# Low-half split of the FFN hidden activations moved from the vector engine's stream to GpSimd's in both FFN phases

A Trainium2 kernel in raw Bass, reviewed for correctness before it was run.

## The reference

~~~python
import numpy as np
import jax
import jax.numpy as jnp
def _softmax(x, axis=-1):
    return jax.nn.softmax(x, axis=axis)
def _gelu(x):
    return jax.nn.gelu(x, approximate=True)
def _silu(x):
    return jax.nn.silu(x)
def _sigmoid(x):
    return jax.nn.sigmoid(x)
def _layernorm(x, axis=-1, eps=1e-05):
    m = jnp.mean(x, axis=axis, keepdims=True)
    v = jnp.var(x, axis=axis, keepdims=True)
    return (x - m) / jnp.sqrt(v + eps)
def _scatter_add(tgt, idx, src, axis=0):
    return tgt.at[idx].add(src)
def _segment_sum(src, seg, n):
    return jax.ops.segment_sum(src, seg, n)
kernel_name = 'mk_macaron_d1_jaxref_r4_7d5bcb'
def setup_inputs(seed: int=0):
    np.random.seed(seed)
    _w = jnp.asarray
    def _L0_attn_setup():
        import jax, jax.numpy as jnp
        import numpy as np
        LOCAL_RADIUS = 127
        TOKENS_PER_BLOCK = 16
        NEG = -1000000000.0
        def _concat_3_blocks(x):
            p = jnp.pad(x, [(0, 0), (1, 1), (0, 0), (0, 0), (0, 0)])
            return jnp.concatenate([p[:, :-2], p[:, 1:-1], p[:, 2:]], axis=2)
        def _softmax_with_extra_logit(x, axis=-1):
            m = jnp.maximum(jax.lax.stop_gradient(x.max(axis, keepdims=True)), 0)
            unnorm = jnp.exp(x - m)
            denom = unnorm.sum(axis, keepdims=True) + jnp.exp(-m)
            return unnorm / denom
        key = jax.random.key(seed)
        ks = jax.random.split(key, 5)
        B, L, D, H, dh = (2, 1024, 256, 16, 64)
        return {'x': jax.random.normal(ks[0], (B, L, D), jnp.float32), 'Wq': jax.random.normal(ks[1], (D, H, dh), jnp.float32) * 0.02, 'Wk': jax.random.normal(ks[2], (D, H, dh), jnp.float32) * 0.02, 'Wv': jax.random.normal(ks[3], (D, H, dh), jnp.float32) * 0.02, 'Wo': jax.random.normal(ks[4], (H, dh, D), jnp.float32) * 0.02}
    _L0_attn_in = _L0_attn_setup()
    def _L0_ffn_setup():
        import jax, jax.numpy as jnp
        import numpy as np
        EPS = 1e-08
        def _ternary_linear(x, w):
            alpha = jnp.mean(jnp.abs(w))
            w_t = jnp.sign(w) * (jnp.abs(w) > 0.5 * alpha).astype(w.dtype)
            w_q = w + jax.lax.stop_gradient(w_t - w)
            d = x.shape[-1]
            rms = jnp.sqrt(jnp.sum(x * x, axis=-1, keepdims=True)) / jnp.sqrt(jnp.asarray(d, x.dtype))
            x_norm = x / (rms + EPS)
            return jnp.einsum('bsd,fd->bsf', x_norm, w_q)
        key = jax.random.key(seed)
        k1, k2, k3 = jax.random.split(key, 3)
        d_model, d_ff = (256, 1024)
        B, S = (4, 1024)
        x = jax.random.normal(k1, (B, S, d_model), dtype=jnp.float32)
        w_up = jax.random.normal(k2, (d_ff, d_model), dtype=jnp.float32) * 0.02
        w_down = jax.random.normal(k3, (d_model, d_ff), dtype=jnp.float32) * 0.02
        return {'x': x, 'w_up': w_up, 'w_down': w_down}
    _L0_ffn_in = _L0_ffn_setup()
    _d = {'L0_attn_x': _L0_attn_in['x'], 'L0_attn_Wq': _L0_attn_in['Wq'], 'L0_attn_Wk': _L0_attn_in['Wk'], 'L0_attn_Wv': _L0_attn_in['Wv'], 'L0_attn_Wo': _L0_attn_in['Wo'], 'L0_ffn_w_up': _L0_ffn_in['w_up'], 'L0_ffn_w_down': _L0_ffn_in['w_down']}
    _x0 = _d['L0_attn_x']
    _d['L0_attn_x'] = jax.random.normal(jax.random.fold_in(jax.random.key(seed), 1), (4, 2048, 256), dtype=_x0.dtype)
    del _x0
    return _d
def reference(L0_attn_x, L0_attn_Wq, L0_attn_Wk, L0_attn_Wv, L0_attn_Wo, L0_ffn_w_up, L0_ffn_w_down):
    def _L0_attn_ref(x, Wq, Wk, Wv, Wo):
        import jax, jax.numpy as jnp
        import numpy as np
        LOCAL_RADIUS = 127
        TOKENS_PER_BLOCK = 16
        NEG = -1000000000.0
        def _concat_3_blocks(x):
            p = jnp.pad(x, [(0, 0), (1, 1), (0, 0), (0, 0), (0, 0)])
            return jnp.concatenate([p[:, :-2], p[:, 1:-1], p[:, 2:]], axis=2)
        def _softmax_with_extra_logit(x, axis=-1):
            m = jnp.maximum(jax.lax.stop_gradient(x.max(axis, keepdims=True)), 0)
            unnorm = jnp.exp(x - m)
            denom = unnorm.sum(axis, keepdims=True) + jnp.exp(-m)
            return unnorm / denom
        B, L, D = x.shape
        H, dh = (Wq.shape[1], Wq.shape[2])
        bl = LOCAL_RADIUS + 1
        nb = L // bl
        G = L // TOKENS_PER_BLOCK
        q = jnp.einsum('bld,dhk->blhk', x, Wq) / jnp.sqrt(jnp.asarray(dh, x.dtype))
        k = jnp.einsum('bld,dhk->blhk', x, Wk)
        v = jnp.einsum('bld,dhk->blhk', x, Wv)
        block_ids = jnp.arange(L) // TOKENS_PER_BLOCK
        one_hot = jax.nn.one_hot(block_ids, G, dtype=x.dtype)
        g = jnp.einsum('bld,lg->bgd', x, one_hot)
        side_k = jnp.einsum('bgd,dhk->bghk', g, Wk)
        side_v = jnp.einsum('bgd,dhk->bghk', g, Wv)
        qb = q.reshape(B, nb, bl, H, dh)
        kb = _concat_3_blocks(k.reshape(B, nb, bl, H, dh))
        vb = _concat_3_blocks(v.reshape(B, nb, bl, H, dh))
        k_cat = jnp.concatenate([kb, jnp.broadcast_to(side_k[:, None], (B, nb, G, H, dh))], axis=2)
        v_cat = jnp.concatenate([vb, jnp.broadcast_to(side_v[:, None], (B, nb, G, H, dh))], axis=2)
        logits = jnp.einsum('bnqhd,bnkhd->bnhqk', qb, k_cat)
        q_idx = jnp.arange(bl)[:, None]
        k_idx = jnp.arange(3 * bl)[None, :]
        rel = k_idx - bl - q_idx
        b_idx = jnp.arange(nb)[:, None, None]
        k_pos = (b_idx - 1) * bl + k_idx
        valid = (jnp.abs(rel) <= LOCAL_RADIUS) & (k_pos >= 0) & (k_pos < L)
        local_bias = jnp.where(valid, 0.0, NEG).astype(logits.dtype)
        side_bias = jnp.zeros((nb, bl, G), logits.dtype)
        bias = jnp.concatenate([local_bias, side_bias], axis=-1)
        logits = logits + bias[None, :, None]
        probs = _softmax_with_extra_logit(logits, axis=-1)
        y = jnp.einsum('bnhqk,bnkhd->bnqhd', probs, v_cat)
        y = y.reshape(B, L, H, dh)
        return jnp.einsum('blhk,hkd->bld', y, Wo)
    def _L0_ffn_ref(x, w_up, w_down):
        import jax, jax.numpy as jnp
        import numpy as np
        EPS = 1e-08
        def _ternary_linear(x, w):
            alpha = jnp.mean(jnp.abs(w))
            w_t = jnp.sign(w) * (jnp.abs(w) > 0.5 * alpha).astype(w.dtype)
            w_q = w + jax.lax.stop_gradient(w_t - w)
            d = x.shape[-1]
            rms = jnp.sqrt(jnp.sum(x * x, axis=-1, keepdims=True)) / jnp.sqrt(jnp.asarray(d, x.dtype))
            x_norm = x / (rms + EPS)
            return jnp.einsum('bsd,fd->bsf', x_norm, w_q)
        h = jax.nn.gelu(_ternary_linear(x, w_up), approximate=False)
        return _ternary_linear(h, w_down)
    x = L0_attn_x
    x = x + 0.5 * _L0_ffn_ref(_layernorm(x, axis=-1), L0_ffn_w_up, L0_ffn_w_down)
    x = x + _L0_attn_ref(_layernorm(x, axis=-1), L0_attn_Wq, L0_attn_Wk, L0_attn_Wv, L0_attn_Wo)
    x = x + 0.5 * _L0_ffn_ref(_layernorm(x, axis=-1), L0_ffn_w_up, L0_ffn_w_down)
    return x
_drawn_inputs = setup_inputs
def setup_inputs(seed=0):
    import zlib
    import numpy as np
    out = dict(_drawn_inputs(seed))
    spreads = {}
    factors = {'L0_attn_Wq': 2.959, 'L0_attn_Wk': 3.139}
    for name, (base, spread) in spreads.items():
        noise = np.random.default_rng([zlib.crc32(name.encode()), seed]).standard_normal(out[name].shape)
        drawn = base * np.exp(spread * noise) if base else spread * noise
        out[name] = jnp.asarray(drawn.astype(out[name].dtype))
    for name, factor in factors.items():
        out[name] = (out[name] * factor).astype(out[name].dtype)
    return out
~~~

## The kernel before

This version passed the check below.

Parts that the change does not touch are left out, as marked.

~~~python
import concourse.bass as bass
import numpy as np
from concourse import mybir
from contextlib import ExitStack
F32 = mybir.dt.float32
F16 = mybir.dt.float16
BF16 = mybir.dt.bfloat16
I32 = mybir.dt.int32
U16 = mybir.dt.uint16
ALU = mybir.AluOpType
ACT = mybir.ActivationFunctionType
AX_X = mybir.AxisListType.X
AX_XY = mybir.AxisListType.XY
RMAX = bass.bass_isa.ReduceOp.max
RADD = bass.bass_isa.ReduceOp.add
P = 128
D = 256
KD = D // P
FF = 1024
NF = FF // P
H, DH = 16, 64
HD = H * DH
NPAIR = H // 2
BATCH, SEQ = 4, 2048
NBLK = BATCH * SEQ // P
BLK_PER_BATCH = SEQ // P
TB = 4
TOK = TB * P
NTILE = NBLK // TB
GROUP = 16
GPB = P // GROUP
LN_EPS = 1e-5
RMS_EPS = 1e-8
NEG = -1.0e30
FRONT, BEHIND = 1, 3
HI, LO = 0, 1
INNER, FIRST, LAST = 0, 1, 2
LEFT, SIDE_TILE, OWN, RIGHT = range(4)
PRELOADED = 2
class Persistent:
    def __init__(self, nc, ctx):
        def sb(name, shape, dt):
            return ctx.enter_context(nc.sbuf_tensor(name, shape, dt))
        self.x = sb("x_resident", [P, FRONT + NBLK + BEHIND, D], F32)
        self.w_up = sb("w_up_ternary_T", [P, KD, FF], F16)
        self.w_down = sb("w_down_ternary_T", [P, NF, D], F16)
# ... lines 47 to 60 left out
def prepare(nc, w, x_in, wq, wk, wv, wo, w_up, w_down):
    with ExitStack() as ctx:
        def sb(name, shape, dt):
            return ctx.enter_context(nc.sbuf_tensor(name, shape, dt))
        def sem(name):
            return ctx.enter_context(nc.semaphore(name))
# ... lines 67 to 80 left out
        turned = [ctx.enter_context(nc.psum_tensor(f"turned{i}", [P, 4, P], F16)) for i in range(2)]
# ... lines 82 to 92 left out
        def _(sp):
# ... lines 94 to 104 left out
            sp.wait_ge(x_loaded, 16)
        @block.gpsimd
        def _(pool):
            for t in (w.ident32, w.ident16, w.mask):
                nc.gpsimd.memset(t[:], 0.0).then_inc(pool_step, 1)
            nc.gpsimd.memset(w.group16[:], 1.0).then_inc(pool_step, 1)
            pool.wait_ge(pool_step, 4)
            for t in (w.ident32, w.ident16):
                nc.gpsimd.affine_select(out=t[:], in_=t[:], compare_op=ALU.not_equal, fill=1.0, base=0,
                                        pattern=[[-1, P]], channel_multiplier=1).then_inc(consts_ready, 1)
            nc.gpsimd.affine_select(out=w.group16[:], in_=w.group16[:], compare_op=ALU.is_ge, fill=0.0,
                                    base=0, pattern=[[-GROUP, GPB]], channel_multiplier=1).then_inc(pool_step, 1)
            pool.wait_ge(pool_step, 5)
            nc.gpsimd.affine_select(out=w.group16[:], in_=w.group16[:], compare_op=ALU.is_ge, fill=0.0,
                                    base=GROUP - 1, pattern=[[GROUP, GPB]],
                                    channel_multiplier=-1).then_inc(consts_ready, 1)
            for tile, sign in ((0, -1), (2, 1), (4, 1), (5, -1)):
                outer = w.mask[:, tile * P:(tile + 1) * P]
                nc.gpsimd.affine_select(out=outer, in_=outer, compare_op=ALU.is_gt, fill=NEG, base=0,
                                        pattern=[[-sign, P]], channel_multiplier=sign).then_inc(consts_ready, 1)
            pool.wait_ge(absum_ready, 2)
            nc.gpsimd.partition_all_reduce(absum_all[:], absum[:], P, RADD).then_inc(absum_everywhere, 1)
            pool.wait_ge(wmax_ready, 4)
            nc.gpsimd.partition_all_reduce(wmax_all[:], wmax[:], P, RMAX).then_inc(wmax_everywhere, 1)
        @block.vector
        def _(dve):
# ... lines 131 to 135 left out
            nc.vector.memset(w.x[:, 0, :], 0.0)
            nc.vector.memset(w.x[:, FRONT + NBLK:, :], 0.0)
            nc.vector.memset(w.g[:, :, :, BATCH * P:], 0.0)
            dve.wait_ge(up_loaded, 16)
# ... lines 140 to 149 left out
            for n, (src, dst) in enumerate(((raw_up, tern_up), (raw_down, tern_down))):
# ... lines 151 to 153 left out
                nc.vector.scalar_tensor_tensor(out=flat_out, in0=flat_in, scalar=thr[:, n:n + 1], in1=positive[:],
                                               op0=ALU.is_gt, op1=ALU.subtract).then_inc(tern_ready, 1)
                dve.wait_ge(tern_ready, n + 1)
            for n in range(4):
# ... lines 158 to 170 left out
            for n, dst in enumerate([*w.wqkv, w.wo]):
                flat = dst[:].rearrange("p s a b -> p s (a b)")
                dve.wait_ge(high_ready, n + 1)
                nc.vector.scalar_tensor_tensor(out=flat[:, LO], in0=raw[n][:], scalar=inv2[:, n:n + 1],
                                               in1=flat[:, HI], op0=ALU.mult, op1=ALU.subtract)
        @block.tensor
        def _(pe):
            pe.wait_ge(consts_ready, 7)
            for n in range(8):
                pe.wait_ge(tern_ready, 1 + n // 4)
                if n >= 2:
                    pe.wait_ge(turn_copied, n - 1)
                for j in range(4):
                    m = (4 * n + j) % 16
                    if n < 4:
                        k, f = divmod(m, NF)
                        src = tern_up[:, f, k * P:(k + 1) * P]
                    else:
                        f, k = divmod(m, KD)
                        src = tern_down[:, k, f * P:(f + 1) * P]
                    last = nc.tensor.transpose(turned[n % 2][:, j, :], src, w.ident16[:])
                last.then_inc(turn_done, 1)
        @block.scalar
        def _(act):
            up = w.w_up[:].rearrange("p k f -> p (k f)")
            down = w.w_down[:].rearrange("p f d -> p (f d)")
            for n in range(8):
                act.wait_ge(turn_done, n + 1)
                dst = (up if n < 4 else down)[:, (n % 4) * 512:(n % 4 + 1) * 512]
                nc.scalar.activation(dst, turned[n % 2][:].rearrange("p a b -> p (a b)"),
                                     ACT.Copy).then_inc(turn_copied, 1)
            act.wait_ge(inv2_ready, 1)
            for n, dst in enumerate([*w.wqkv, w.wo]):
                nc.scalar.activation(dst[:, HI].rearrange("p a b -> p (a b)"), raw[n][:], ACT.Copy,
                                     scale=inv2[:, n:n + 1]).then_inc(high_ready, 1)
def ffn_phase(nc, w, x_in=None, out=None):
    first = x_in is not None
    tag = "a" if first else "c"
    LAG, RING_H = 3, 4
    with ExitStack() as ctx:
        def sb(name, shape, dt):
            return ctx.enter_context(nc.sbuf_tensor(f"{name}_{tag}", shape, dt))
        def psum(name, shape, dt=F32):
            return ctx.enter_context(nc.psum_tensor(f"{name}_{tag}", shape, dt))
        def sem(name):
            return ctx.enter_context(nc.semaphore(f"{name}_{tag}"))
        stats = sb("stats", [P, TB, 6], F32)
        mv = sb("mean_var", [P, TB, 2], F32)
        pow_in = sb("pow_in", [P, 2, TB], F32)
        pow_exp = sb("pow_exp", [P, 3, TB], F32)
        pow_out = sb("pow_out", [P, 2, TB], F32)
        rms_eps = sb("rms_eps", [P, TB], F32)
        rms = sb("rms", [P, TB], F32)
        in_scale = sb("in_scale", [P, TB], F32)
        xn = [sb(f"x_normed{b}", [P, 2, D], F32) for b in range(2)]
        xt = [[sb(f"xT{s}{b}", [P, KD, 2 * P], F16) for b in range(2)] for s in "hl"]
        h = [sb(f"h{b}", [P, FF], F32) for b in range(2)]
        h_parts = [[sb(f"h{s}{b}", [P, FF], F16) for b in range(RING_H)] for s in "hl"]
        hT = [[sb(f"hT{s}{b}", [P, NF, P], F16) for b in range(RING_H)] for s in "hl"]
        squares = sb("squares", [P, FF], F32)
        ms = [sb(f"mean_square{b}", [P, TB], F32) for b in range(2)]
        h_rms = sb("h_rms", [P, TB], F32)
        h_rms_eps = sb("h_rms_eps", [P, TB], F32)
        out_scale = sb("out_scale", [P, TB], F32)
        stats2 = sb("stats2", [P, TB, 6], F32)
        mv2 = sb("mean_var2", [P, TB, 2], F32)
        var_eps2 = sb("var_eps2", [P, TB], F32)
        rstd2 = sb("rstd2", [P, TB], F32)
        xn2 = [sb(f"x_normed2{b}", [P, 2, D], F32) for b in range(2)]
        group32 = sb("group_one_hot32", [P, GPB], F32)
        xT_ps = psum("xT_ps", [P, KD, 2 * P])
        h_ps = [psum(f"h_ps{b}", [P, FF]) for b in range(2)]
        y_ps = psum("y_ps", [P, TB, D])
        g_ps = psum("g_ps", [P, KD, TB * GPB])
        x_loaded = [sem(f"x_loaded{b}") for b in range(8)] if first else []
        const_ready, group_ready = sem("const_ready"), sem("group_ready")
        dve_step = sem("dve_step")
        var_ready, rstd_ready, xn_ready = sem("var_ready"), sem("rstd_ready"), sem("xn_ready")
        turned, xhi_ready, xlo_ready = sem("turned"), sem("xhi_ready"), sem("xlo_ready")
        up_done, gelu_done, hhi_ready, hlo_ready = sem("up_done"), sem("gelu_done"), sem("hhi_ready"), sem("hlo_ready")
        h_turned = [[sem(f"h{s}_turned{b}") for b in range(RING_H)] for s in "hl"]
        sq_done, rms_step, h_rms_step = sem("sq_done"), sem("rms_step"), sem("h_rms_step")
        h_rms_ready, down_done, y_added = sem("h_rms_ready"), sem("down_done"), sem("y_added")
        var2_ready, rstd2_ready, xn2_ready = sem("var2_ready"), sem("rstd2_ready"), sem("xn2_ready")
        side_done, g_copied, stored = sem("side_done"), sem("g_copied"), sem("stored")
        block = ctx.enter_context(nc.Block())
        STEPS = range(NBLK + (9 if first else 4))
        @block.sync
        def _(sp):
            if first:
                src = x_in.rearrange("b (n p) d -> p (b n) d", p=P)
                def load(n):
                    sp.dma_start(w.x[:, FRONT + n:FRONT + n + 1, :], src[:, n:n + 1, :]).then_inc(x_loaded[n % 8], 16)
            def turn_h(n, s, ready):
                sp.wait_ge(ready, n + 1)
                if n >= RING_H and s == HI:
                    sp.wait_ge(down_done, n - RING_H + 1)
                sp.dma_start_transpose(hT[s][n % RING_H][:], h_parts[s][n % RING_H][:]).then_inc(h_turned[s][n % RING_H], 16)
            if out is not None:
                dst = out.rearrange("b (n p) d -> p (b n) d", p=P)
                def store(n):
                    sp.wait_ge(y_added, n + 1)
                    sp.dma_start(dst[:, n:n + 1, :], w.x[:, FRONT + n:FRONT + n + 1, :]).then_inc(stored, 16)
            ahead = PRELOADED * TB + 4
            if first:
                for n in range(PRELOADED * TB, ahead):
                    load(n)
            for n in range(NBLK):
                turn_h(n, HI, hhi_ready)
                turn_h(n, LO, hlo_ready)
                if first and n + ahead < NBLK:
                    load(n + ahead)
                if out is not None and n >= 6:
                    store(n - 6)
            if out is not None:
                for n in range(NBLK - 6, NBLK):
                    store(n)
                sp.wait_ge(stored, 16 * NBLK)
            for s in (HI, LO):
                for b in range(RING_H):
                    sp.wait_ge(h_turned[s][b], 16 * (NBLK // RING_H))
        @block.gpsimd
        def _(pool):
            nc.gpsimd.memset(pow_exp[:, 0], -0.5).then_inc(const_ready, 1)
            nc.gpsimd.memset(pow_exp[:, 1:], 0.5).then_inc(const_ready, 1)
            pool.wait_ge(const_ready, 2)
            def rstd(t):
                pool.wait_ge(var_ready, t + 1)
                nc.gpsimd.tensor_tensor(pow_out[:], pow_in[:], pow_exp[:, 1:], ALU.pow).then_inc(rms_step, 1)
                pool.wait_ge(rms_step, 2 * t + 1)
                nc.gpsimd.tensor_scalar(rms_eps[:], pow_out[:, 0], RMS_EPS, None, ALU.mult).then_inc(rms_step, 1)
                pool.wait_ge(rms_step, 2 * t + 2)
                nc.gpsimd.tensor_tensor(rms[:], rms_eps[:], pow_out[:, 1], ALU.add).then_inc(rstd_ready, 1)
            def hidden_rms(t):
                pool.wait_ge(sq_done, TB * t + TB)
                nc.gpsimd.tensor_tensor(h_rms[:], ms[t % 2][:], pow_exp[:, 1], ALU.pow).then_inc(h_rms_step, 1)
                pool.wait_ge(h_rms_step, t + 1)
                nc.gpsimd.tensor_scalar(h_rms_eps[:], h_rms[:], 2 * RMS_EPS, None, ALU.add).then_inc(h_rms_ready, 1)
            def rstd_second(t):
                pool.wait_ge(var2_ready, t + 1)
                nc.gpsimd.tensor_tensor(rstd2[:], var_eps2[:], pow_exp[:, 0], ALU.pow).then_inc(rstd2_ready, 1)
            rstd(0)
            for t in range(NTILE + 1):
                if t >= 1:
                    hidden_rms(t - 1)
                if t + 1 < NTILE:
                    rstd(t + 1)
                if first and t >= 1:
                    rstd_second(t - 1)
        @block.vector
        def _(dve):
            done = [0]
            def step_of(ins):
                done[0] += 1
                ins.then_inc(dve_step, 1)
                dve.wait_ge(dve_step, done[0])
            def normalise_begin(t):
                if first and t >= PRELOADED:
                    for n in range(TB * t, TB * t + TB):
                        dve.wait_ge(x_loaded[n % 8], (n // 8) * 16)
                for c in range(TB):
                    last = nc.vector.bn_stats(stats[:, c], w.block(TB * t + c))
                step_of(last)
                for c in range(TB):
                    last = nc.vector.bn_aggr(mv[:, c], stats[:, c])
                step_of(last)
                nc.vector.tensor_scalar(pow_in[:, 0], mv[:, :, 1], LN_EPS, None, ALU.add)
                nc.vector.tensor_scalar(pow_in[:, 1], mv[:, :, 1], 0.0, None, ALU.max).then_inc(var_ready, 1)
            def normalise_end(p):
                t, half = divmod(p, 2)
                if half == 0:
                    dve.wait_ge(rstd_ready, t + 1)
                    step_of(nc.vector.reciprocal(in_scale[:], rms[:]))
                if p >= 2:
                    dve.wait_ge(turned, p - 1)
                for c in (2 * half, 2 * half + 1):
                    nc.vector.tensor_scalar(xn[half][:, c % 2], w.block(TB * t + c), mv[:, c, 0:1], in_scale[:, c:c + 1],
                                            ALU.subtract, ALU.mult).then_inc(xn_ready, 1)
            def x_lo(p):
                dve.wait_ge(xhi_ready, p + 1)
                nc.vector.tensor_tensor(xt[LO][p % 2][:], xT_ps[:], xt[HI][p % 2][:], ALU.subtract).then_inc(xlo_ready, 1)
            def h_lo(n):
                dve.wait_ge(hhi_ready, n + 1)
                if n >= RING_H:
                    dve.wait_ge(h_turned[LO][n % RING_H], 16 * (n // RING_H))
                nc.vector.tensor_tensor(h_parts[LO][n % RING_H][:], h[n % 2][:], h_parts[HI][n % RING_H][:],
                                        ALU.subtract).then_inc(hlo_ready, 1)
            def output_scale(t):
                dve.wait_ge(h_rms_ready, t + 1)
                if t >= 1:
                    dve.wait_ge(y_added, TB * t)
                step_of(nc.vector.reciprocal(out_scale[:], h_rms_eps[:]))
            def add_output(n):
                dve.wait_ge(down_done, n // 2 * 2 + 2)
                nc.vector.scalar_tensor_tensor(out=w.block(n), in0=y_ps[:, n % TB], scalar=out_scale[:, n % TB:n % TB + 1],
                                               in1=w.block(n), op0=ALU.mult, op1=ALU.add).then_inc(y_added, 1)
            def second_begin(t):
                dve.wait_ge(y_added, TB * t + TB)
                for c in range(TB):
                    last = nc.vector.bn_stats(stats2[:, c], w.block(TB * t + c))
                step_of(last)
                for c in range(TB):
                    last = nc.vector.bn_aggr(mv2[:, c], stats2[:, c])
                step_of(last)
                nc.vector.tensor_scalar(var_eps2[:], mv2[:, :, 1], LN_EPS, None, ALU.add).then_inc(var2_ready, 1)
            def second_end(p):
                t, half = divmod(p, 2)
                if half == 0:
                    dve.wait_ge(rstd2_ready, t + 1)
                if p >= 2:
                    dve.wait_ge(side_done, p - 1)
                for c in (2 * half, 2 * half + 1):
                    nc.vector.tensor_scalar(xn2[half][:, c % 2], w.block(TB * t + c), mv2[:, c, 0:1], rstd2[:, c:c + 1],
                                            ALU.subtract, ALU.mult).then_inc(xn2_ready, 1)
            def side_split(t):
                dve.wait_ge(side_done, 2 * t + 2)
                at = slice(t * TB * GPB, (t + 1) * TB * GPB)
                step_of(nc.vector.tensor_copy(w.g[:, :, HI, at], g_ps[:]))
                nc.vector.tensor_tensor(w.g[:, :, LO, at], g_ps[:], w.g[:, :, HI, at],
                                        ALU.subtract).then_inc(g_copied, 1)
            nc.vector.tensor_copy(group32[:], w.group16[:]).then_inc(group_ready, 1)
            normalise_begin(0)
            normalise_end(0)
            normalise_end(1)
            x_lo(0)
            for n in STEPS:
                t, i = divmod(n, TB)
                more = t + 1 < NTILE
                behind = 1 <= t <= NTILE
                earlier = first and 2 <= t < NTILE + 2
                if i == 0:
                    if more:
                        normalise_begin(t + 1)
                    if t < NTILE:
                        x_lo(2 * t + 1)
                    if first and t >= 3:
                        side_split(t - 3)
                if i == 1:
                    if behind:
                        output_scale(t - 1)
                        add_output(TB * (t - 1))
                        add_output(TB * (t - 1) + 1)
                    if more:
                        normalise_end(2 * (t + 1))
                    if earlier:
                        second_end(2 * (t - 2))
                if i == 2:
                    if more:
                        normalise_end(2 * (t + 1) + 1)
                    if earlier:
                        second_end(2 * (t - 2) + 1)
                if i == 3:
                    if behind:
                        add_output(TB * (t - 1) + 2)
                        add_output(TB * (t - 1) + 3)
                    if more:
                        x_lo(2 * (t + 1))
                    if first and behind:
                        second_begin(t - 1)
                if n < NBLK:
                    h_lo(n)
        @block.tensor
        def _(pe):
            def turn(p):
                if p >= 1:
                    pe.wait_ge(xlo_ready, p)
                for c in range(2):
                    pe.wait_ge(xn_ready, 2 * p + c + 1)
                    for k in range(KD):
                        last = nc.tensor.transpose(xT_ps[:, k, c * P:(c + 1) * P], xn[p % 2][:, c, k * P:(k + 1) * P],
                                                   w.ident32[:])
                last.then_inc(turned, 1)
            def up(n):
                pe.wait_ge(xlo_ready, n // 2 + 1)
                if n >= 2:
                    pe.wait_ge(gelu_done, n - 1)
                tok = slice((n % 2) * P, (n % 2) * P + P)
                for half in range(2):
                    f = slice(half * (FF // 2), (half + 1) * (FF // 2))
                    for k in range(KD):
                        for s in (HI, LO):
                            last = nc.tensor.matmul(h_ps[n % 2][:, f], xt[s][(n // 2) % 2][:, k, tok], w.w_up[:, k, f],
                                                    start=(k == 0 and s == HI), stop=(k == KD - 1 and s == LO))
                last.then_inc(up_done, 1)
            def down(n):
                if n >= TB:
                    pe.wait_ge(y_added, n // 2 * 2 - TB + 2)
                for s in (HI, LO):
                    pe.wait_ge(h_turned[s][n % RING_H], 16 * (n // RING_H + 1))
                    for f in range(NF):
                        last = nc.tensor.matmul(y_ps[:, n % TB], hT[s][n % RING_H][:, f], w.w_down[:, f],
                                                start=(s == HI and f == 0), stop=(s == LO and f == NF - 1))
                last.then_inc(down_done, 1)
            def side(p):
                t, half = divmod(p, 2)
                pe.wait_ge(xn2_ready, 2 * p + 2)
                if half == 0 and t >= 1:
                    pe.wait_ge(g_copied, t)
                for k in range(KD):
                    for c in (2 * half, 2 * half + 1):
                        last = nc.tensor.matmul(g_ps[:, k, c * GPB:(c + 1) * GPB], xn2[half][:, c % 2, k * P:(k + 1) * P],
                                                group32[:], start=True, stop=True)
                last.then_inc(side_done, 1)
            pe.wait_ge(group_ready, 1)
            turn(0)
            for n in STEPS:
                t, i = divmod(n, TB)
                if n < NBLK:
                    up(n)
                if n == 0:
                    turn(1)
                if 0 <= n - LAG < NBLK:
                    down(n - LAG)
                if i >= 2 and t + 1 < NTILE:
                    turn(2 * (t + 1) + i - 2)
                if first and i >= 2 and 2 <= t < NTILE + 2:
                    side(2 * (t - 2) + i - 2)
        @block.scalar
        def _(act):
            def x_hi(p):
                act.wait_ge(turned, p + 1)
                if p >= 2:
                    act.wait_ge(up_done, 2 * p - 2)
                nc.scalar.activation(xt[HI][p % 2][:], xT_ps[:], ACT.Copy).then_inc(xhi_ready, 1)
            def hidden(n):
                act.wait_ge(up_done, n + 1)
                if n >= 2:
                    act.wait_ge(hlo_ready, n - 1)
                nc.scalar.activation(h[n % 2][:], h_ps[n % 2][:], ACT.Gelu).then_inc(gelu_done, 1)
                act.wait_ge(gelu_done, n + 1)
                if n >= RING_H:
                    act.wait_ge(h_turned[HI][n % RING_H], 16 * (n // RING_H))
                nc.scalar.activation(h_parts[HI][n % RING_H][:], h[n % 2][:], ACT.Copy).then_inc(hhi_ready, 1)
                t, c = divmod(n, TB)
                if n >= 1:
                    act.wait_ge(sq_done, n)
                nc.scalar.activation(squares[:], h[n % 2][:], ACT.Square, scale=2.0 * FF ** -0.5,
                                     accum_out=ms[t % 2][:, c:c + 1]).then_inc(sq_done, 1)
            x_hi(0)
            for n in STEPS:
                t, i = divmod(n, TB)
                if n < NBLK:
                    hidden(n)
                if n == 0:
                    x_hi(1)
                if i >= 2 and t + 1 < NTILE:
                    x_hi(2 * (t + 1) + i - 2)
def attention_phase(nc, w):
    V1, Q0, XTR, Q1, K0, YT1, K1, OUTP, YT0, V0 = PLAIN = range(10)
    SK0, SK1, SV0, SV1 = range(10, 14)
    FIRST_ORDER = [SK1, V1, Q0, XTR, Q1, SV1, K0, YT1, K1, OUTP, YT0, V0]
    LAST_ORDER = [V1, Q0, XTR, Q1, K0, YT1, K1, SK0, OUTP, YT0, V0, SV0]
    SIDE_LAST, RIGHT_FIRST, OWN_FIRST = ORDERS = ((LEFT, OWN, RIGHT, SIDE_TILE), (RIGHT, LEFT, OWN, SIDE_TILE),
                                                  (OWN, RIGHT, LEFT, SIDE_TILE))
    MASK_OF = {SIDE_LAST: 0, RIGHT_FIRST: 4, OWN_FIRST: 3}
    PIECES = [[(V1, 0)], [(V1, 1)], [(Q0, 0)], [(Q0, 1)], [(XTR, 0), (Q1, 0)], [(Q1, 1)], [(K0, 0)], [(K0, 1), (YT1, 0)],
              [(K1, 0)], [(K1, 1)], [(OUTP, 0)], [(OUTP, 1)], [(OUTP, 2)], [(OUTP, 3)],
              [(YT0, 0), (V0, 0)], [(V0, 1)]]
    XTR_SLOT = 4
    FIRST_SIDE = {0: SK1, 5: SV1}
    LAST_SIDE = {9: SK0, 15: SV0}
    TURNS = (XTR, YT1, YT0)
    KEYS, QUERIES, VALUES = (K0, K1, SK0, SK1), (Q0, Q1), (V0, V1, SV0, SV1)
    SECOND = (K1, Q1, V1, SK1, SV1, YT1)
    N_PIECES = {k: 1 if k in TURNS else 4 if k == OUTP else 2 for k in range(14)}
    NI = len(PLAIN)
    RING = 4
    SIDE = RING
    U = RING * H
    ROUNDS = BLK_PER_BATCH // RING
    STATS_SLOT, NORM_SLOT = 12, 14
    SCORE_AHEAD, EXP_AHEAD, SPLIT_AHEAD, TURN_AHEAD, PV_LAG = 4, 3, 2, 1, 3
    NBUF = 4
    NPARTS = 6
    CLEARED = 1 + NBUF + NPARTS + 1 + 3
    CAST_BY_DVE = 3
    PRE = [(XTR, 0), (K0, 0), (K1, 0), (XTR, 1), (V0, 0), (V1, 0), (K0, 1), (K1, 1), (V0, 1), (Q0, 0), (Q1, 0),
           (SV0, 0), (SK0, 0)]
    PRE_ORDER = [kind for kind, _ in PRE]
    PRE_ITEMS = len(PRE)
    with ExitStack() as ctx:
        def sb(name, shape, dt):
            return ctx.enter_context(nc.sbuf_tensor(name, shape, dt))
        def psum(name, shape, dt=F32):
            return ctx.enter_context(nc.psum_tensor(name, shape, dt))
        def sem(name):
            return ctx.enter_context(nc.semaphore(name))
        stats = sb("b_stats", [P, 6], F32)
        mv = sb("b_mean_var", [P, 2], F32)
        var_eps = sb("b_var_eps", [P, 1], F32)
        minus_half = sb("b_minus_half", [P, 1], F32)
        rstd = sb("b_rstd", [P, 1], F32)
        xn = sb("b_x_normed", [P, D], F32)
        xt = [sb(f"b_xT{n}", [P, KD, 2, P], F16) for n in range(2)]
        qs = sb("q_parts", [P, 2, 2, HD], F16)
        kr = sb("k_parts", [P, RING + 1, 2, HD], F16)
# ... lines 567 to 637 left out
        class End(At):
            def __init__(self):
                self.first = self.last = False
                self.heads, self.halves, self.blocks = NBLK * H, NBLK * 2, NBLK
                self.items = PRE_ITEMS + 4 * BATCH + NI * NBLK
                self.his = PRE_ITEMS + 4 * BATCH + (NI - 1) * NBLK
        def bank_of_item(n):
            return item_ps[n % 2]
# ... lines 646 to 705 left out
        def _(sp):
# ... lines 707 to 721 left out
            for v in range(TURN_AHEAD - NPARTS, TURN_AHEAD):
                sp.wait_ge(turned[ring(end, v)], turn_count(end, v))
        @block.gpsimd
        def _(pool):
            nc.gpsimd.memset(minus_half[:], -0.5).then_inc(half_set, 1)
            pool.wait_ge(half_set, 1)
            def inverse_deviation(n):
                pool.wait_ge(var_done, n + 1)
                nc.gpsimd.tensor_tensor(rstd[:], var_eps[:], minus_half[:], ALU.pow).then_inc(rstd_done, 1)
            def split_low(at, v):
                cols = columns(place_of(at, v))
                pool.wait_ge(phi_done[v % 4], at.quarters + v // 4 + 1)
                nc.gpsimd.tensor_tensor(parts_of[ring(at, v)][:, LO, low_columns(place_of(at, v))], probs[v % NBUF][:, cols],
                                        parts_of[ring(at, v)][:, HI, cols], ALU.subtract).then_inc(plo_done.sem, 1)
            def body(at, b):
                for u in range(U):
# ... lines 738 to 741 left out
            inverse_deviation(0)
            nc.gpsimd.memset(vr[:, 2:], 0.0).then_inc(cleared, 1)
            inverse_deviation(1)
            for t in (*probs, *parts_of, yt):
                nc.gpsimd.memset(t[:], 0.0).then_inc(cleared, 1)
            nc.gpsimd.memset(sums[:], 1.0).then_inc(cleared, 1)
            nc.gpsimd.memset(bias[:], 0.0).then_inc(cleared, 1)
            nc.gpsimd.memset(extra[:], 1.0).then_inc(cleared, 1)
            inverse_deviation(2)
            pool.sem_inc(plo_done.sem, NBUF)
            start = At(0, 0)
            for v in range(SPLIT_AHEAD):
                split_low(start, v)
            batches(pool, body)
        @block.tensor
        def _(pe):
            def parts(out, left, right, tiles, n):
                for k in tiles:
                    for m, (a, b) in enumerate(((HI, HI), (HI, LO), (LO, HI))):
                        last = nc.tensor.matmul(out, left(k, a), right(k, b), start=(k == 0 and m == 0),
                                                stop=(k == n - 1 and m == 2))
# ... lines 763 to 800 left out
            def scores(at, v):
# ... lines 802 to 811 left out
                while todo:
# ... lines 813 to 815 left out
                    todo = todo[n:]
                    for q_part, k_part in ((HI, HI), (HI, LO), (LO, HI)):
                        ends = not todo and q_part == LO
                        even = nc.tensor.matmul(score_ps[v % NBUF][:, t * P:(t + n) * P],
                                                qs[0:DH, j % 2, q_part, cols], kr[0:DH, slot:slot + n, k_part, cols],
# ... lines 821 to 827 left out
            def values(at, v):
# ... lines 829 to 835 left out
                low = 4 if place_of(at, v) == INNER else 3
                passes = [(t, slot, a, b) for t, slot in tiles_of(at, v) for a, b in ((HI, HI), (HI, LO), (LO, HI))]
                for n, (t, slot, a, b) in enumerate(passes):
                    last = nc.tensor.matmul(out, pt[ring(at, v)][:, low * a + t, :],
# ... lines 840 to 934 left out
        def _(act):
            def high(kind, index, bank, xt_parity, slot, waits=()):
                act.wait_ge(item_done, index + 1)
                for s, n in waits:
                    act.wait_ge(s, n)
                dst, src = destination(kind, HI, xt_parity, slot), result(kind, bank)
                nc.scalar.activation(dst, src, ACT.Copy).then_inc(hi_done, 1)
            for index, (kind, n) in enumerate(PRE):
# ... lines 943 to 969 left out
            def split_high(at, v):
# ... lines 971 to 974 left out
                act.wait_ge(turned[ring(at, v)], turn_count(at, v - NPARTS))
                nc.scalar.activation(parts_of[ring(at, v)][:, HI, cols], probs[v % NBUF][:, cols],
                                     ACT.Copy).then_inc(phi_done[v % 4], 1)
            def body(at, b):
# ... lines 979 to 994 left out
        def _(dve):
# ... lines 996 to 1001 left out
            def low(kind, hi_index, bank, xt_parity, slot):
                dve.wait_ge(hi_done, hi_index + 1)
                dst, hi = (destination(kind, part, xt_parity, slot) for part in (LO, HI))
                src = result(kind, bank)
                nc.vector.tensor_tensor(dst, src, hi, ALU.subtract).then_inc(lo_done, 1)
            def largest(at, v):
                j, h = divmod(v, H)
# ... lines 1009 to 1014 left out
            def split_high(at, v):
# ... lines 1016 to 1019 left out
                dve.wait_ge(turned[ring(at, v)], turn_count(at, v - NPARTS))
                nc.vector.tensor_copy(parts_of[ring(at, v)][:, HI, cols], probs[v % NBUF][:, cols]
                                      ).then_inc(phi_done[v % 4], 1)
            def add_out(index, n, bank):
# ... lines 1024 to 1038 left out
            def normalise_x(n, items_before):
                dve.wait_ge(rstd_done, n + 1)
                if items_before is not None:
                    dve.wait_ge(item_done, items_before)
                nc.vector.tensor_scalar(xn[:], w.block(n), mv[:, 0:1], rstd[:], ALU.subtract,
                                        ALU.mult).then_inc(xn_done, 1)
            def denominators(at, v):
# ... lines 1046 to 1074 left out
            PER_ROUND = RING * (2 + 2 * 2)
# ... lines 1076 to 1109 left out
            low(YT1, end.his, y_ps[1], 0, 0)
            add_out(end.items + 1, NBLK - 1, item_ps[0])
_INS = ["L0_attn_x", "L0_attn_Wq", "L0_attn_Wk", "L0_attn_Wv", "L0_attn_Wo", "L0_ffn_w_up", "L0_ffn_w_down"]
def build(nc, x, wq, wk, wv, wo, w_up, w_down, out):
# ... lines 1114 to 1119 left out
def kernel(**inputs):
# ... lines 1121 to 1124 left out
    for name in _INS:
        a = np.ascontiguousarray(inputs[name])
        arrays[f"in_{name}"] = a
        args.append(nc.dram_tensor(f"in_{name}", a.shape, mybir.dt.from_np(a.dtype), kind="ExternalInput").ap())
    args.append(nc.dram_tensor("out_x", (BATCH, SEQ, D), F32, kind="ExternalOutput").ap())
# ... lines 1130 to 1133 left out
~~~

## The change

The change takes the subtraction that forms the low fp16 part of the hidden activations, `h_lo`, off the vector engine and gives it to GpSimd, which has little to do in the FFN phases. The four splits of each tile are placed around `hidden_rms`, `rstd` and `rstd_second`, so that the reciprocal deviation for the next tile is still ready in time. The `hhi_ready`, `h_turned` and `hlo_ready` handshakes keep their counts. The vector engine still does normalisation, the x split and the output additions.

~~~diff
--- before.py
+++ after.py
@@ -308,14 +308,26 @@
                 nc.gpsimd.tensor_scalar(h_rms_eps[:], h_rms[:], 2 * RMS_EPS, None, ALU.add).then_inc(h_rms_ready, 1)
             def rstd_second(t):
                 pool.wait_ge(var2_ready, t + 1)
                 nc.gpsimd.tensor_tensor(rstd2[:], var_eps2[:], pow_exp[:, 0], ALU.pow).then_inc(rstd2_ready, 1)
+            def h_lo(n):
+                pool.wait_ge(hhi_ready, n + 1)
+                if n >= RING_H:
+                    pool.wait_ge(h_turned[LO][n % RING_H], 16 * (n // RING_H))
+                nc.gpsimd.tensor_tensor(h_parts[LO][n % RING_H][:], h[n % 2][:], h_parts[HI][n % RING_H][:],
+                                        ALU.subtract).then_inc(hlo_ready, 1)
             rstd(0)
             for t in range(NTILE + 1):
                 if t >= 1:
                     hidden_rms(t - 1)
+                if t < NTILE:
+                    h_lo(TB * t)
                 if t + 1 < NTILE:
                     rstd(t + 1)
+                if t < NTILE:
+                    h_lo(TB * t + 1)
+                    h_lo(TB * t + 2)
+                    h_lo(TB * t + 3)
                 if first and t >= 1:
                     rstd_second(t - 1)
         @block.vector
         def _(dve):
@@ -348,14 +360,8 @@
                                             ALU.subtract, ALU.mult).then_inc(xn_ready, 1)
             def x_lo(p):
                 dve.wait_ge(xhi_ready, p + 1)
                 nc.vector.tensor_tensor(xt[LO][p % 2][:], xT_ps[:], xt[HI][p % 2][:], ALU.subtract).then_inc(xlo_ready, 1)
-            def h_lo(n):
-                dve.wait_ge(hhi_ready, n + 1)
-                if n >= RING_H:
-                    dve.wait_ge(h_turned[LO][n % RING_H], 16 * (n // RING_H))
-                nc.vector.tensor_tensor(h_parts[LO][n % RING_H][:], h[n % 2][:], h_parts[HI][n % RING_H][:],
-                                        ALU.subtract).then_inc(hlo_ready, 1)
             def output_scale(t):
                 dve.wait_ge(h_rms_ready, t + 1)
                 if t >= 1:
                     dve.wait_ge(y_added, TB * t)
@@ -426,10 +432,8 @@
                     if more:
                         x_lo(2 * (t + 1))
                     if first and behind:
                         second_begin(t - 1)
-                if n < NBLK:
-                    h_lo(n)
         @block.tensor
         def _(pe):
             def turn(p):
                 if p >= 1:
~~~

## The check

The check is the build for the chip, then a run in the instruction-level simulator with its race detector on. The run must end, and the outputs must be finite and agree with the reference within bounds. The ways it can end:

A. it passes
B. a data race: two accesses to the same memory (SBUF, PSUM or DRAM) that nothing orders, a PSUM bank conflict among them
C. a semaphore race: a wait that different increments can meet, or an increment or clear that is not ordered with a wait and can change what the wait sees
D. deadlock or hang: instructions wait on each other for ever, whether the build finds the cycle, the simulator stops, or the run times out
E. NaN or inf turns up in an output or on the way
F. wrong values: finite, but they differ from the reference by more than the check allows
G. a read of memory that was never written or still holds another tile's data, or an access out of bounds
H. the build refuses the kernel: no space, an operand or instruction that the hardware rules do not allow, or a check of the builder such as low-precision accumulation
I. the chip stops the program with an error

## The review, before the run

**Operands of the moved instruction.** `h_lo(n)` on GpSimd reads SBUF fp32 and fp16 and writes SBUF fp16. No PSUM is involved, and `split_low` already runs a similar GpSimd subtraction. The result is the same, so numerics do not move.

**h and h_parts.**
- `h[n % 2]` is rewritten by `hidden(n)` after `act.wait_ge(hlo_ready, n - 1)`, which covers `h_lo(n-2)`. That wait also covers the reader `h_lo(n-4)` of `h_parts[HI]`.
- `h_parts[LO]` is rewritten after `h_turned[LO][n % RING_H]` reaches `16 * (n // RING_H)`, which is exactly the earlier transposes of that slot.
- `hlo_ready` still gets 64 increments from one engine, in order.

**Deadlock.**
- GpSimd trip t runs `hidden_rms(t-1)`, `h_lo(4t)`, `rstd(t+1)`, `h_lo(4t+1..4t+3)`, `rstd_second(t-1)`.
- `rstd(t+1)` needs `normalise_begin(t+1)` at DVE step 4t. Its predecessors reach back only to `h_lo(4t-4)`, `rstd(t)` and `down(4t-5)`.
- `hidden_rms(t-1)` needs `hidden(4t-1)`, which needs `h_lo(4t-3)`, already issued.
- `rstd_second(t-1)` needs DVE step 4t+3, hence `down(4t-1)` and `x_hi(2t+2)`. The latter sits behind `hidden(4t+2)`, which needs only `h_lo(4t)`.
- No cycle appears, and the tail trips are consistent.

**Orderings that DVE's `h_lo` used to carry.** `hlo_ready` no longer says anything about DVE progress by itself, so each buffer shared by DVE and another engine needs a fresh look.
- `xt`: `x_hi(p)` waits `up_done`, and `x_lo` follows `xhi_ready`. Safe.
- `xT_ps`: `turn(p)` waits `xlo_ready`. Safe.
- `pow_in` and `rms`: ordered by `rstd_ready` and `var_ready`. Safe.
- `var_eps2` and `rstd2`: ordered by `rstd2_ready` and `var2_ready`. Safe.
- `ms[t % 2]`: `hidden(4t)` waits `h_lo(4t-2)`, which follows `hidden_rms(t-2)` on GpSimd. Safe.
- `y_ps` and `g_ps` banks: their own semaphores are unchanged.

**h_rms_eps, the least trusted place.** It is a single buffer. GpSimd writes it in `hidden_rms(t)`, and DVE reads it in `nc.vector.reciprocal(out_scale[:], h_rms_eps[:])` of `output_scale(t-1)`, at DVE step 4t+1. No semaphore is dedicated to this reuse.

Before the change, `output_scale(t-1)` preceded DVE's `h_lo(4t+1)`. That gave `hlo_ready` 4t+2, which `hidden(4t+3)` awaited, and so `sq_done` 4t+4, which `hidden_rms(t)` awaits.

After the change, for t < 15 another path remains. DVE's `normalise_end(2t+2)` follows `output_scale(t-1)`. PE's `turn(2t+2)` at step 4t+2 waits for its `xn_ready`, and `up(4t+3)` follows on PE.

For t = 15 there is no next tile and therefore no such turn. In phase "a", `side(26)` at PE step 62 waits `xn2_ready` 54, from `second_end(26)` at DVE step 61 after `output_scale(14)`. `up(63)` follows, so that phase is covered.

Phase "c" has no `side`. The possible links are these:
- `up(63)` needs `xlo_ready` 32, from DVE step 60.
- `down(59)`, before it on PE, needs `y_added` 56, from DVE step 59.
- `down(60)` needs `y_added` 58 but comes after `up(63)`.
- `h_lo(63)` and `hidden(63)` need the transposes of block 59. These follow SP's `store(52)`, with `y_added` 53.
- The last `var_ready` wait is for 16, from DVE step 56.

None reaches DVE step 61. The write of `h_rms_eps` by `hidden_rms(15)` is unordered with the read by `output_scale(14)`. In time the read normally comes well before the write, so values should be right. A detector that follows happens-before should still report it. A more lenient one, which credits a wait with increments beyond its threshold, could miss it.

Chances: A 22%, B 69%, C 2%, D 3%, E 0.5%, F 1.5%, G 0.5%, H 1%, I 0.5%.

Forecast: B

## The result

The version failed with a data race.

~~~text
RaceCondition: Single-core race (core 0)
WRITE(h_rms_eps_c) without proper synchronization with prior op READ(h_rms_eps_c) which is DVE instruction #4601, but this WRITE is only synchronized with DVE instructions through #4600.
Prior Instruction I-53817 : DVE Reciprocal wait:S[y_added_c]>=56 out=[dt.float32@out_scale_c_set:[[4, 128], [1, 4]]] in=[dt.float32@h_rms_eps_c_set:[[4, 128], [1, 4]]]  update:S[dve_step_c]++1
Current Instruction I-53246 :  PL TensorScalarPtr wait:S[h_rms_step_c]>=16 out=[dt.float32@h_rms_eps_c_set:[[4, 128], [1, 4]]] in=[dt.float32@h_rms_c_set:[[4, 128], [1, 4]], 0.00000002] op0=AluOpType.add reverse0=False op1=AluOpType.bypass reverse1=False apply_transpose=False is_tensor_scalar_addr=False is_scalar_tensor_tensor=False is_tensor_tensor_scan=False negate_second_output=False  update:S[h_rms_ready_c]++1
~~~

## The repair

A later version passed the same check. Against the failing version:

~~~diff
--- before.py
+++ after.py
@@ -299,18 +299,20 @@
                 nc.gpsimd.tensor_tensor(pow_out[:], pow_in[:], pow_exp[:, 1:], ALU.pow).then_inc(rms_step, 1)
                 pool.wait_ge(rms_step, 2 * t + 1)
                 nc.gpsimd.tensor_scalar(rms_eps[:], pow_out[:, 0], RMS_EPS, None, ALU.mult).then_inc(rms_step, 1)
                 pool.wait_ge(rms_step, 2 * t + 2)
                 nc.gpsimd.tensor_tensor(rms[:], rms_eps[:], pow_out[:, 1], ALU.add).then_inc(rstd_ready, 1)
             def hidden_rms(t):
                 pool.wait_ge(sq_done, TB * t + TB)
                 nc.gpsimd.tensor_tensor(h_rms[:], ms[t % 2][:], pow_exp[:, 1], ALU.pow).then_inc(h_rms_step, 1)
                 pool.wait_ge(h_rms_step, t + 1)
+                if t >= 1:
+                    pool.wait_ge(y_added, TB * t - 2)
                 nc.gpsimd.tensor_scalar(h_rms_eps[:], h_rms[:], 2 * RMS_EPS, None, ALU.add).then_inc(h_rms_ready, 1)
             def rstd_second(t):
                 pool.wait_ge(var2_ready, t + 1)
                 nc.gpsimd.tensor_tensor(rstd2[:], var_eps2[:], pow_exp[:, 0], ALU.pow).then_inc(rstd2_ready, 1)
             def h_lo(n):
                 pool.wait_ge(hhi_ready, n + 1)
                 if n >= RING_H:
                     pool.wait_ge(h_turned[LO][n % RING_H], 16 * (n // RING_H))
                 nc.gpsimd.tensor_tensor(h_parts[LO][n % RING_H][:], h[n % 2][:], h_parts[HI][n % RING_H][:],
~~~

## Why

**The buffer.** `h_rms_eps` is one buffer, used by every tile. GpSimd writes it in `hidden_rms(t)` and DVE reads it in `nc.vector.reciprocal(out_scale[:], h_rms_eps[:])` of `output_scale(t)`. The write announces itself with `h_rms_ready`, so each read is ordered after its own write. Nothing in the failing version's `hidden_rms` waits for the previous tile's read before overwriting. That order always came from other handshakes.

**The two instructions.** The reported write waits for `h_rms_step_c` at 16. `hidden_rms` waits for `t + 1`, so this is `hidden_rms(15)`, the last tile of phase "c". The reported read waits for `y_added_c` at 56. `output_scale` waits for `TB * t`, so this is `output_scale(14)`, which DVE issues at step 61.

**The order before the change.** DVE's `h_lo(61)` followed `output_scale(14)` in step 61 and raised `hlo_ready` to 62. `hidden(63)` waited for that with `act.wait_ge(hlo_ready, n - 1)`, and it raised `sq_done` to 64, which `hidden_rms(15)` waits for. Moving `h_lo` to GpSimd removed this chain, because `hlo_ready` 62 then comes from GpSimd and no longer shows that DVE has passed `output_scale(14)`.

**Why only the last tile of phase "c".**
- For t < 15, `normalise_end(2 * (t + 1))` follows `output_scale(t - 1)` on DVE. The turn of that pair on PE waits for its `xn_ready`, and `up(4t+3)` follows on PE, leading to `sq_done` 4t+4.
- At t = 15 there is no next tile to normalise.
- In phase "a", `side(26)` stands in, since it waits for `xn2_ready` 54 from DVE step 61. Phase "c" has no `side`.
- In phase "c" the latest DVE result that reaches the write is `x_lo(31)` at step 60, through `xlo_ready` 32, `up(63)`, `hidden(63)` and `sq_done` 64. The reciprocal comes next on DVE.

The message agrees with this: the read is DVE instruction #4601 and the write is synchronised only through #4600.

**The repair.** The lines `if t >= 1:` and `pool.wait_ge(y_added, TB * t - 2)` in `hidden_rms` remove the fault. At t = 15 the wait is for 58, which `add_output(57)` raises. DVE issues `add_output(57)` after `output_scale(14)` in step 61, and `step_of` makes DVE wait for the reciprocal to complete before either addition. The write is therefore ordered after the read. For any t ≥ 1, 4t-2 is the second addition of tile t-1, which follows `output_scale(t - 1)`.

This is a cure, because it adds a real wait between reader and writer rather than hiding the report. It cannot block GpSimd for ever: `hidden_rms(t)` runs in trip t+1, after all the splits of tile t have been issued, and `add_output(4t-3)` needs nothing GpSimd issues later. The passing run agrees.

`TB * t - 3`, reached by the first addition, would also order the pair (not run). The moved `h_lo`, its `hhi_ready` and `h_turned` waits, its `hlo_ready` increment and its place in the GpSimd loop are unchanged by the repair and were not at fault in themselves.

**What is not settled.** One report is shown, so the run does not show whether other pairs would have followed; the passing repair shows that none remained for the detector once this wait was in. That phase "a" and the earlier tiles were ordered without the new wait is read from the code; the report shown names only tile 15 of phase "c", and the repair adds the wait to both phases. Taking #4600 to be `x_lo(31)` fits the program order, but the message does not name it.

## On a chip

It could do harm, though the window looks narrow from the code: if DVE were late, GpSimd would replace tile 14's value with tile 15's and blocks 56 to 59 of the last phase would be scaled wrongly, with no error raised. The Trainium skill's architecture page says the engines run in parallel and synchronise only through semaphores, so nothing on the chip forbids this. In the code GpSimd issues four splits, `h_lo(60)` to `h_lo(63)`, between producing tile 14's value and overwriting it, so DVE would have to lag by all of that; no chip run is shown.

## The review in hindsight

The forecast was right in letter, buffer, trip and phase. The deciding step was to stop treating `hlo_ready` as a plain data handshake. The review noted that "`hlo_ready` no longer says anything about DVE progress" and then re-derived the order buffer by buffer.

For `h_rms_eps` it did not stop at the path that still covers t < 15. It worked the last tile with numbers, found `side(26)` covering phase "a", and listed the latest remaining links in phase "c". It ended at `xlo_ready` 32 from DVE step 60, one step short of the read. The tool's #4600 against #4601 fits that same gap.

The 22% left on A rested partly on a detector that might credit a wait with later increments. The run shows that this detector did not do so for this pair.

## What to carry to other kernels

When an instruction moves from one engine's queue to another, its semaphore no longer vouches by itself for what the old engine issued before it. For every buffer shared with the old engine, find the wait that orders the next write after the last read, and check it again without the moved instruction. Work the last trips separately in each variant of the code, because work for a next tile that supplied the order can be missing there. A direct wait by the writer on something the reader's engine signals once the read has completed is a safer guard than a chain through unrelated handshakes.
